# Pre-loading five semaphores and shifting every wait on them in the K/V projection loop and the running-max loop

A Trainium2 kernel in raw Bass, reviewed for correctness before it was run.

## The reference

~~~python
import numpy as np
import jax
import jax.numpy as jnp
def _softmax(x, axis=-1):
    return jax.nn.softmax(x, axis=axis)
def _gelu(x):
    return jax.nn.gelu(x, approximate=True)
def _silu(x):
    return jax.nn.silu(x)
def _sigmoid(x):
    return jax.nn.sigmoid(x)
def _layernorm(x, axis=-1, eps=1e-05):
    m = jnp.mean(x, axis=axis, keepdims=True)
    v = jnp.var(x, axis=axis, keepdims=True)
    return (x - m) / jnp.sqrt(v + eps)
def _scatter_add(tgt, idx, src, axis=0):
    return tgt.at[idx].add(src)
def _segment_sum(src, seg, n):
    return jax.ops.segment_sum(src, seg, n)
kernel_name = 'mk_xattn_ffn_d1_seqx_r8_d71348'
def setup_inputs(seed: int=0):
    np.random.seed(seed)
    _w = jnp.asarray
    def _rec_inputs():
        import jax
        import jax.numpy as jnp
        _rk = jax.random.key(seed)
        x = -0.0002928 + 1 * jax.random.normal(jax.random.fold_in(_rk, 1), (1, 1024, 128), jnp.float32)
        _lenS = 1024 - jax.random.randint(jax.random.fold_in(_rk, 7), (1,), 0, max(1, 1024 // 4) + 1, jnp.int32)
        _lenS2 = 6404 - jax.random.randint(jax.random.fold_in(_rk, 8), (1,), 0, max(1, 6404 // 4) + 1, jnp.int32)
        _ctx_1024P = jax.random.normal(jax.random.fold_in(_rk, 11), (1, 16, 128), jnp.float32)
        _ctx_1024c = jax.random.dirichlet(jax.random.fold_in(_rk, 511), 0.3 * jnp.ones((16,), jnp.float32), (1, 6404))
        _ctx_1024t = jnp.einsum('bsk,bkd->bsd', _ctx_1024c, _ctx_1024P)
        _ctx_1024t = _ctx_1024t * jax.lax.rsqrt(jnp.mean(jnp.square(_ctx_1024t)) + 1e-12) * 0.953939
        ctx_1024 = -1.39393e-06 + 0.999914 * (_ctx_1024t + 0.3 * jax.random.normal(jax.random.fold_in(_rk, 611), (1, 6404, 128), jnp.float32))
        _validS = jnp.arange(1024)[None, :] < _lenS[:, None]
        _validS2 = jnp.arange(6404)[None, :] < _lenS2[:, None]
        _causal = jnp.tril(jnp.ones((1024, 1024), dtype=bool))
        mask_SxS2_bk1 = jnp.broadcast_to(_validS2[0:1, :], (1024, 6404))
        return (x, ctx_1024, mask_SxS2_bk1)
    x, ctx_1024, mask_SxS2_bk1 = _rec_inputs()
    def _L0_xattn_setup():
        import jax, jax.numpy as jnp
        import numpy as np
        B, S, D, H = (2, 256, 128, 16)
        HW = D // H
        MASK_FILL = -100000000.0
        key0 = jax.random.key(seed)
        ks = jax.random.split(key0, 12)
        inp = {'query': jax.random.normal(ks[0], (B, S, D), jnp.float32), 'key': jax.random.normal(ks[1], (B, S, D), jnp.float32), 'value': jax.random.normal(ks[2], (B, S, D), jnp.float32), 'mask': jax.random.randint(ks[3], (S, S), 0, 2).astype(jnp.bool_), 'Wq': jax.random.normal(ks[4], (H, HW, D), jnp.float32) * 0.02, 'bq': jnp.zeros((H, HW), jnp.float32), 'Wk': jax.random.normal(ks[5], (H, HW, D), jnp.float32) * 0.02, 'bk': jnp.zeros((H, HW), jnp.float32), 'Wv': jax.random.normal(ks[6], (H, HW, D), jnp.float32) * 0.02, 'bv': jnp.zeros((H, HW), jnp.float32), 'Wo': jax.random.normal(ks[7], (D, H, HW), jnp.float32) * 0.02, 'bo': jnp.zeros((D,), jnp.float32)}
        return inp
    _L0_xattn_all = _L0_xattn_setup()
    _L0_xattn_in = {k: v for k, v in _L0_xattn_all.items() if k in ('Wq', 'bq', 'Wk', 'bk', 'Wv', 'bv', 'Wo', 'bo')}
    del _L0_xattn_all
    def _L0_ffn_setup():
        import jax, jax.numpy as jnp
        import numpy as np
        H, I, E_ROUTED, TOP_K = (128, 352, 7, 2)
        B, S = (4, 256)
        def _expert(h, g, u, d):
            return jnp.einsum('...i,hi->...h', jax.nn.silu(h @ g.T) * (h @ u.T), d)
        key = jax.random.key(seed)
        ks = jax.random.split(key, 10)
        sc = 0.02
        return {'x': jax.random.normal(ks[0], (B, S, H), dtype=jnp.float32), 'sg': jax.random.normal(ks[1], (I, H), dtype=jnp.float32) * sc, 'su': jax.random.normal(ks[2], (I, H), dtype=jnp.float32) * sc, 'sd': jax.random.normal(ks[3], (H, I), dtype=jnp.float32) * sc, 'rg': jax.random.normal(ks[4], (E_ROUTED, I, H), dtype=jnp.float32) * sc, 'ru': jax.random.normal(ks[5], (E_ROUTED, I, H), dtype=jnp.float32) * sc, 'rd': jax.random.normal(ks[6], (E_ROUTED, H, I), dtype=jnp.float32) * sc, 'wr': jax.random.normal(ks[7], (E_ROUTED, H), dtype=jnp.float32) * sc, 'rb': jnp.zeros((E_ROUTED,), dtype=jnp.float32)}
    _L0_ffn_all = _L0_ffn_setup()
    _L0_ffn_in = {k: v for k, v in _L0_ffn_all.items() if k in ('sg', 'su', 'sd', 'rg', 'ru', 'rd', 'wr', 'rb')}
    del _L0_ffn_all
    return {'x': x, 'ctx_1024': ctx_1024, 'mask_SxS2_bk1': mask_SxS2_bk1, 'L0_xattn_Wq': _L0_xattn_in['Wq'], 'L0_xattn_bq': _L0_xattn_in['bq'], 'L0_xattn_Wk': _L0_xattn_in['Wk'], 'L0_xattn_bk': _L0_xattn_in['bk'], 'L0_xattn_Wv': _L0_xattn_in['Wv'], 'L0_xattn_bv': _L0_xattn_in['bv'], 'L0_xattn_Wo': _L0_xattn_in['Wo'], 'L0_xattn_bo': _L0_xattn_in['bo'], 'L0_ffn_sg': _L0_ffn_in['sg'], 'L0_ffn_su': _L0_ffn_in['su'], 'L0_ffn_sd': _L0_ffn_in['sd'], 'L0_ffn_rg': _L0_ffn_in['rg'], 'L0_ffn_ru': _L0_ffn_in['ru'], 'L0_ffn_rd': _L0_ffn_in['rd'], 'L0_ffn_wr': _L0_ffn_in['wr'], 'L0_ffn_rb': _L0_ffn_in['rb']}
def reference(x, ctx_1024, mask_SxS2_bk1, L0_xattn_Wq, L0_xattn_bq, L0_xattn_Wk, L0_xattn_bk, L0_xattn_Wv, L0_xattn_bv, L0_xattn_Wo, L0_xattn_bo, L0_ffn_sg, L0_ffn_su, L0_ffn_sd, L0_ffn_rg, L0_ffn_ru, L0_ffn_rd, L0_ffn_wr, L0_ffn_rb):
    import jax
    import jax.numpy as jnp
    def _L0_xattn_ref(query, key, value, mask, Wq, bq, Wk, bk, Wv, bv, Wo, bo):
        import jax, jax.numpy as jnp
        import numpy as np
        B, S, D, H = (2, 256, 128, 16)
        HW = D // H
        MASK_FILL = -100000000.0
        q = jnp.einsum('bsd,hwd->bhsw', query, Wq) + bq[:, None, :]
        k = jnp.einsum('btd,hwd->bhtw', key, Wk) + bk[:, None, :]
        v = jnp.einsum('btd,hwd->bhtw', value, Wv) + bv[:, None, :]
        logits = jnp.einsum('bhsw,bhtw->bhst', q, k)
        logits = jnp.where(mask, MASK_FILL, logits)
        score = jax.nn.softmax(logits, axis=-1)
        attn = jnp.einsum('bhst,bhtw->bhsw', score, v) / jnp.sqrt(jnp.float32(HW))
        out = jnp.einsum('bhsw,ohw->bso', attn, Wo) + bo
        return out
    def _L0_ffn_ref(x, sg, su, sd, rg, ru, rd, wr, rb):
        import jax, jax.numpy as jnp
        import numpy as np
        H, I, E_ROUTED, TOP_K = (128, 352, 7, 2)
        B, S = (4, 256)
        def _expert(h, g, u, d):
            return jnp.einsum('...i,hi->...h', jax.nn.silu(h @ g.T) * (h @ u.T), d)
        shared_out = _expert(x, sg, su, sd)
        logits = x @ wr.T + rb
        probs = jax.nn.softmax(logits, axis=-1)
        scores, idx = jax.lax.top_k(probs, TOP_K)
        scores = scores / scores.sum(axis=-1, keepdims=True)
        w = jnp.sum(scores[..., None] * jax.nn.one_hot(idx, E_ROUTED, dtype=x.dtype), axis=-2)
        out = shared_out
        for e in range(E_ROUTED):
            out = out + w[..., e:e + 1] * _expert(x, rg[e], ru[e], rd[e])
        return out
    x = x + _L0_xattn_ref(_layernorm(x, axis=-1), ctx_1024, ctx_1024, mask_SxS2_bk1, L0_xattn_Wq, L0_xattn_bq, L0_xattn_Wk, L0_xattn_bk, L0_xattn_Wv, L0_xattn_bv, L0_xattn_Wo, L0_xattn_bo)
    x = x + _L0_ffn_ref(_layernorm(x, axis=-1), L0_ffn_sg, L0_ffn_su, L0_ffn_sd, L0_ffn_rg, L0_ffn_ru, L0_ffn_rd, L0_ffn_wr, L0_ffn_rb)
    return x
_drawn_inputs = setup_inputs
def setup_inputs(seed=0):
    import zlib
    import numpy as np
    out = dict(_drawn_inputs(seed))
    spreads = {'L0_xattn_bq': (0.0, 0.8),
     'L0_xattn_bk': (0.0, 0.8),
     'L0_xattn_bv': (0.0, 0.8),
     'L0_xattn_bo': (0.0, 0.1),
     'L0_ffn_rb': (0.0, 0.8)}
    factors = {'ctx_1024': 7.0,
     'L0_xattn_Wq': 8.0,
     'L0_xattn_Wk': 8.0,
     'L0_xattn_Wv': 6.277,
     'L0_xattn_Wo': 4.663,
     'L0_ffn_sg': 5.295,
     'L0_ffn_su': 4.881,
     'L0_ffn_sd': 4.889,
     'L0_ffn_rg': 8.0,
     'L0_ffn_ru': 8.0,
     'L0_ffn_rd': 8.0,
     'L0_ffn_wr': 8.0}
    for name, (base, spread) in spreads.items():
        noise = np.random.default_rng([zlib.crc32(name.encode()), seed]).standard_normal(out[name].shape)
        drawn = base * np.exp(spread * noise) if base else spread * noise
        out[name] = jnp.asarray(drawn.astype(out[name].dtype))
    for name, factor in factors.items():
        out[name] = (out[name] * factor).astype(out[name].dtype)
    return out
~~~

## The kernel before

This version passed the check below.

Parts that the change does not touch are left out, as marked.

~~~python
from contextlib import ExitStack
import concourse.bass as bass
from concourse import mybir
F32 = mybir.dt.float32
BF16 = mybir.dt.bfloat16
I32 = mybir.dt.int32
U8 = mybir.dt.uint8
ALU = mybir.AluOpType
ACT = mybir.ActivationFunctionType
AX = mybir.AxisListType.X
P = 128
KT = 128
BLK = 2 * KT
HW = 8
PARTS = 3
Q_TERM = (0, 1, 2, 0, 1, 0)
K_TERM = (0, 0, 0, 1, 1, 2)
MASK_ROW = len(Q_TERM) * HW
MAX_ROW = MASK_ROW + 1
ROWS = MAX_ROW + PARTS
HALF = 64
BIG = float(2.0 ** 100)
FLOOR = -1.0e9
def padded_keys(T):
    return -(-T // BLK) * BLK
def xattn_moe(nc, x, ctxT, mask, wqT, bq, wkT, bk, wvT, bv, woT, bo, gu, dn, wrT, rb, out, T):
    S, D = x.shape
    QT = S // P
    QC = S // 512
    TP = ctxT.shape[1]
    NB = TP // BLK
    NT = TP // KT
    H = D // HW
    NP = H // 2
    STAGES = NP + 2
    E, _, I2 = gu.shape
    I = I2 // 2
    ER = E - 1
    ICH = [(o, min(P, I - o)) for o in range(0, I, P)]
    NI = len(ICH)
    assert D == P and QC == 2 and QT == 8 and H == 16 and NI == 3 and E % 2 == 0
    k_scr = nc.dram_tensor("k_scr", (H, MAX_ROW, TP), BF16, kind="Internal").ap()
    v_scr = nc.dram_tensor("v_scr", (NT, KT, H * (HW + 1)), F32, kind="Internal").ap()
    q_scr = nc.dram_tensor("q_scr", (PARTS, D, S), BF16, kind="Internal").ap()
    m_scr = nc.dram_tensor("m_scr", (NP, PARTS, 2 * QT, P), BF16, kind="Internal").ap()
    with ExitStack() as ctx:
        def sb(name, shape, dt=F32):
            return ctx.enter_context(nc.sbuf_tensor(name, shape, dt))
        def sem(name):
            return ctx.enter_context(nc.semaphore(name))
        PS = ctx.enter_context(nc.psum_tensor("PS", [P, 8, 512], F32))
        SM = 4
        OB = 6
# ... lines 54 to 136 left out
        k_mm = sem("k_mm")
        v_mm = sem("v_mm")
        k_split = sem("k_split")
        v_evac = sem("v_evac")
        v_stored = sem("v_stored")
        k_stored = sem("k_stored")
        ring_in = [sem("ring_in0"), sem("ring_in1")]
# ... lines 144 to 149 left out
        max_init = sem("max_init")
        max_fold = sem("max_fold")
        max_split = sem("max_split")
        max_stored = sem("max_stored")
        max_in = sem("max_in")
        o_evac = sem("o_evac")
        w_in = [sem("w_in0"), sem("w_in1")]
        gu_ready = sem("gu_ready")
        silu_done = sem("silu_done")
        hid_done = sem("hid_done")
        w_copied = sem("w_copied")
        y_ready = sem("y_ready")
        y_used = sem("y_used")
        out_done = sem("out_done")
        N_CONST = 13
        N_SMALL = 10
        def pair_slice(L):
            if L < 2:
                return slice(L, L + 3, 2), None, 0
            if L < NP:
                return slice(L - 2, L + 1, 2), 0, 1
            return slice(L - 4, L - 1, 2), 1, None
        V_XN1 = 8
        V_QPARTS = 13
        V_AND = 26
        V_OR = 28
        V_FLAG = 31
        V_MROW = 32
        V_CSUM = 42
        V_NORM = 49
        V_ATT = 56
        V_ATT_T = 57
        V_XN2 = 66
        V_XN2_T = 67
        V_GAP = 80
        def block_of(it, first):
            return nc.s_assert_within(it + first, 0, NB - 1, skip_runtime_bounds_check_because="it < NB - first")
        block = ctx.enter_context(nc.Block())
        @block.sync
        def _(sp):
            sp.dma_start(x_sb[:, :, :], x.rearrange("(t p) d -> p t d", p=P)).then_inc(x_in, 16)
            for t in range(QT):
                sp.dma_start(mask_sb[:, t, :], mask[t * P:(t + 1) * P, :]).then_inc(mask_in[t], 16)
                if t == QT // 2 - 1:
                    sp.dma_start(ctx_all[:, :], ctxT).then_inc(ctx_in, 16)
            sp.wait_ge(dve_step, V_QPARTS)
            sp.dma_start(q_scr.rearrange("j r q -> r j q"), q_parts[:, :, :]).then_inc(q_stored, 16)
            sp.wait_ge(q_stored, 16)
            q_src = q_scr.rearrange("j (p h w) q -> j h w p q", h=2, w=HW)
            for h in range(2):
                for t, j in enumerate(Q_TERM):
                    r0 = h * HALF + t * HW
                    sp.dma_start(q_st[r0:r0 + HW, :, :], q_src[j, h]).then_inc(q_stacked, 16)
            sp.wait_ge(dve_step, V_MROW)
            sp.dma_start(k_scr[:, MASK_ROW, :].rearrange("h (t k) -> t h k", k=KT),
                         mrow_bf[:, :].unsqueeze(1).to_broadcast([NT, H, KT])).then_inc(mrow_stored, 16)
            sp.wait_ge(ctl_ready, 1)
            first = sp.value_load(ctl[0:1, 0:1], min_val=0, max_val=NB - 1)
            nblk = sp.value_load(ctl[0:1, 2:3], min_val=1, max_val=NB)
            with sp.Fori(0, nblk) as it:
                blk = block_of(it, first)
                sp.wait_ge(v_evac, it + 1)
                sp.dma_start(v_scr[bass.ds(blk * 2, 2), :, :].rearrange("t k n -> k t n"),
                             v_blk[:, :, :, :].rearrange("p t h w -> p t (h w)")).then_inc(v_stored, 16)
                sp.wait_ge(k_split, it * 5 + 5)
                for t, j in enumerate(K_TERM):
                    sp.dma_start(k_scr[:, t * HW:(t + 1) * HW, bass.ds(blk * BLK, BLK)],
                                 k_parts[:, j, bass.ds(blk * BLK, BLK)]).then_inc(k_stored, 16)
            k_src = k_scr.rearrange("(p h) r k -> h r p k", h=2)
            for L in range(STAGES):
                pairs, exp_at, _ = pair_slice(L)
                s = max(L - 2, 0)
                with sp.Fori(0, nblk) as it:
                    blk = block_of(it, first)
                    g2 = sp.snap((it + nblk * L) * 2)
                    for b in range(2):
                        sp.wait_ge(tile_done, g2 + (b + 1))
                        for h in range(2):
                            sp.dma_start(k_ring[h * HALF:h * HALF + MAX_ROW, b, :, :],
                                         k_src[h, :, pairs, bass.ds(blk * BLK + b * KT, KT)]) \
                                .then_inc(ring_in[b], 16)
                        n0 = s * 2 * (HW + 1)
                        sp.dma_start(v_ring[:, b, :],
                                     v_scr[bass.ds(blk * 2 + b, 1), :, n0:n0 + 2 * (HW + 1)]
                                     .rearrange("t k n -> k (t n)")).then_inc(ring_in[b], 16)
            def load_expert(e, b):
                sp.dma_start(w_gu[:, b, :], gu[bass.ds(e, 1), :, :].rearrange("e d i -> d (e i)")) \
                    .then_inc(w_in[b], 16)
                sp.dma_start(w_dn[:, b, 0:2, :],
                             dn[bass.ds(e, 1), 0:2 * P, :].rearrange("e (c i) o -> i (e c) o", i=P)) \
                    .then_inc(w_in[b], 16)
                sp.dma_start(w_dn[0:ICH[2][1], b, 2, :],
                             dn[bass.ds(e, 1), 2 * P:I, :].rearrange("e i o -> i (e o)")).then_inc(w_in[b], 16)
            load_expert(0, 0)
            load_expert(1, 1)
            with sp.Fori(0, E // 2 - 1) as i:
                for b in range(2):
                    sp.wait_ge(y_ready, i * 4 + (2 * b + 2 + 2))
                    load_expert(i * 2 + (2 + b), b)
            out_v = out.rearrange("a (t p) d -> p (a t) d", p=P)
            for c in range(QC):
                sp.wait_ge(y_used, 2 * (E - 1) + c + 1 + 2)
                sp.dma_start(out_v[:, 4 * c:4 * c + 4, :], acc[:, 4 * c:4 * c + 4, :]).then_inc(out_done, 16)
            sp.wait_ge(out_done, 16 * QC)
        @block.gpsimd
        def _(pool):
            made = 0
            def const(ins):
                nonlocal made
                made += 1
                ins.then_inc(consts, 1)
            const(nc.gpsimd.memset(ident[:, :], 0.0))
            const(nc.gpsimd.memset(neg_ident[:, :], 0.0))
            pool.wait_ge(consts, 2)
            const(nc.gpsimd.affine_select(out=ident[:, :], in_=ident[:, :], compare_op=ALU.not_equal, fill=1.0,
                                          base=0, pattern=[[-1, P]], channel_multiplier=1))
            const(nc.gpsimd.affine_select(out=neg_ident[:, :], in_=neg_ident[:, :], compare_op=ALU.not_equal,
                                          fill=-BIG, base=0, pattern=[[-1, P]], channel_multiplier=1))
            const(nc.gpsimd.memset(ones_f[:, :], 1.0))
            const(nc.gpsimd.memset(ones_b[:, :], 1.0))
            const(nc.gpsimd.memset(zeros_b[:, :], 0.0))
            const(nc.gpsimd.memset(q_rows[:, :], 0.0))
            const(nc.gpsimd.memset(v_blk[:, :, :, :], 1.0))
            const(nc.gpsimd.iota(blk_idx[:, :], pattern=[[1, NB]], base=-(NB - 1), channel_multiplier=0))
            const(nc.gpsimd.iota(e_rank[:, :], pattern=[[-1, ER]], base=ER, channel_multiplier=0))
            const(nc.gpsimd.memset(k_ring[:, :, :, :], -1.0))
            pool.wait_ge(consts, N_CONST - 1)
            const(nc.gpsimd.memset(q_rows[0:1, :], 1.0))
            assert made == N_CONST
            pool.wait_ge(consts, N_CONST)
            for h in range(2):
                r0 = h * HALF + MASK_ROW
                pool.dma_start(q_st[r0:r0 + 1 + PARTS, :, :],
                               q_rows[:, :].unsqueeze(1).to_broadcast([1 + PARTS, NP, S])).then_inc(q_rows_in, 16)
            pool.wait_ge(csum_done, 1)
            pool.wait_ge(ctl_ready, 1)
            first = pool.value_load(ctl[0:1, 0:1], min_val=0, max_val=NB - 1)
            mixed = pool.value_load(ctl[0:1, 1:2], min_val=0, max_val=1)
            nblk = pool.value_load(ctl[0:1, 2:3], min_val=1, max_val=NB)
            with pool.Fori(0, nblk) as it:
                blk = block_of(it, first)
                pool.wait_ge(v_mm, it)
                nc.gpsimd.tensor_copy(ctx_blk[:, :], ctx_all[:, bass.ds(blk * BLK, BLK)]).then_inc(ctx_copied, 1)
            pool.wait_ge(k_stored, nblk * (16 * len(K_TERM)))
            pool.wait_ge(v_stored, nblk * 16)
            pool.wait_ge(mrow_stored, 16)
            pool.sem_inc(tile_done, 2)
            for L in range(STAGES):
                with pool.If(mixed > 0):
                    with pool.Fori(0, nblk) as it:
                        blk = block_of(it, first)
                        g2 = pool.snap((it + nblk * L) * 2)
                        for b in range(2):
                            pool.wait_ge(tile_done, g2 + (b + 1))
                            nc.gpsimd.tensor_copy(m_ring[:, b, :, :],
                                                  mask_sb[:, :, bass.ds(blk * BLK + b * KT, KT)]) \
                                .then_inc(mask_tile, 1)
                if L < NP:
                    pool.wait_ge(max_split, 5 * (L + 1))
                    for b in range(4):
                        pool.dma_start(m_scr[L, :, :, 32 * b:32 * b + 32].rearrange("j c q -> c j q"),
                                       max_p[32 * b:32 * b + 2 * QT, :, :]).then_inc(max_stored, 16)
                    pool.wait_ge(max_stored, 64 * (L + 1))
                    for h in range(2):
                        r0 = h * HALF + MAX_ROW
                        pool.dma_start(q_st[r0:r0 + PARTS, L, :],
                                       m_scr[L, :, h * QT:(h + 1) * QT, :].rearrange("j t q -> j (t q)")) \
                            .then_inc(max_in, 16)
        @block.scalar
        def _(act):
            for dst, src in ((wq_sb[:, :], wqT), (bq_sb[:, :], bq), (wk_sb[:, :], wkT), (bk_sb[:, :], bk),
                             (wv_sb[:, :], wvT), (wo_sb[:, :], woT), (wr_sb[:, :], wrT),
                             (bv_sb[:, :], bv.to_broadcast([P, D])), (bo_sb[:, :], bo.to_broadcast([P, D])),
                             (rb_sb[:, :], rb.to_broadcast([P, ER]))):
                act.dma_start(dst, src).then_inc(small_in, 16)
            act.sem_inc(exp_done, 2)
            done = 0
            def step(ins):
                nonlocal done
                done += 1
                ins.then_inc(act_step, 1)
            def std_dev(v_at):
                act.wait_ge(dve_step, v_at)
                step(nc.scalar.activation(st8[:, 3, :], st8[:, 2, :], ACT.Sqrt))
            std_dev(V_XN1 - 2)
            for c in range(QC):
                act.wait_ge(pe_step, c + 1)
                step(nc.scalar.activation(xnT[:, c * 512:(c + 1) * 512], PS[:, c, :], ACT.Copy))
            act.wait_ge(ctx_in, 16)
            nc.scalar.activation(ctx_all[:, :], ctx_all[:, :], ACT.Copy, accum_out=csum[:, :]).then_inc(csum_done, 1)
            act.wait_ge(dve_step, V_AND)
            act.wait_ge(q_stored, 16)
            step(nc.scalar.activation(flags_bf[:, 0, :], mask_and[:, :].bitcast(U8), ACT.Copy))
            act.wait_ge(ctl_ready, 1)
            nblk = act.value_load(ctl[0:1, 2:3], min_val=1, max_val=NB)
            act.wait_ge(consts, N_CONST)
            with act.Fori(0, nblk) as it:
                act.wait_ge(v_mm, it + 1)
                act.wait_ge(v_stored, it * 16)
                nc.scalar.activation(v_blk[:, :, :, 0:HW],
                                     PS[:, 1, 0:2 * D].rearrange("p (t h w) -> p t h w", t=2, w=HW),
                                     ACT.Copy).then_inc(v_evac, 1)
            for L in range(2, STAGES):
                s = L - 2
                with act.Fori(0, nblk) as it:
                    g = act.snap(it + nblk * L)
                    e4 = act.snap((it + nblk * s) * 4)
                    for b in range(2):
                        act.wait_ge(tile_done, g * 2 + (b + 1))
                        for h in range(2):
                            act.wait_ge(sc_ready, e4 + (2 * b + h + 1))
                            nc.scalar.activation(prob[:, b, h, :],
                                                 PS[:, 2 * h:2 * h + 2, :].rearrange("p c q -> p (c q)"),
                                                 ACT.Exp).then_inc(exp_done, 1)
                act.wait_ge(tile_done, nblk * (2 * (L + 1)) + 2)
                nc.scalar.activation(o_sb[:, s, :], PS[:, OB + s % 2, :], ACT.Copy).then_inc(o_evac, 1)
            act.wait_ge(pe_step, 17)
            step(nc.scalar.activation(xnT[:, 0:512], PS[:, 0, :], ACT.Copy))
            std_dev(V_XN2 - 2)
            act.wait_ge(pe_step, 20)
            step(nc.scalar.activation(xnT[:, 0:512], PS[:, 0, :], ACT.Copy))
            act.wait_ge(dve_step, V_GAP)
            step(nc.scalar.activation(rs[:, 3, :], rs[:, 2, :], ACT.Exp))
            assert done == 8, done
            with act.Fori(0, E // 2) as i:
                for b in range(2):
                    for c in range(QC):
                        for ic, (_, n) in enumerate(ICH):
                            k = 6 * b + 3 * c + ic
                            act.wait_ge(gu_ready, i * 12 + (k + 1))
                            nc.scalar.activation(sg[0:n, k % 2, :], PS[0:n, k % 2, :], ACT.Silu) \
                                .then_inc(silu_done, 1)
        @block.tensor
        def _(pe):
            done = 0
            def step(ins):
                nonlocal done
                done += 1
                ins.then_inc(pe_step, 1)
            def transpose_tiles(src, c, bank):
                for j in range(4):
                    last = nc.tensor.transpose(PS[:, bank, j * P:(j + 1) * P], src[:, 4 * c + j, :], ident[:, :])
                step(last)
            pe.sem_inc(y_ready, 2)
            pe.wait_ge(consts, N_CONST)
            pe.wait_ge(dve_step, V_XN1)
            for c in range(QC):
                transpose_tiles(tmp_b, c, c)
            pe.wait_ge(small_in, 16 * N_SMALL)
            for c in range(QC):
                pe.wait_ge(act_step, 2 + c)
                step(nc.tensor.matmul(PS[:, 2 + c, :], wq_sb[:, :], xnT[:, c * 512:(c + 1) * 512],
                                      start=True, stop=True))
            pe.wait_ge(act_step, 4)
            pe.wait_ge(dve_step, V_OR)
            with pe.Fori(0, NT) as t:
                for a in range(2):
                    nc.tensor.matmul(PS[:, 4, bass.ds(t + a * NT, 1)], flags_bf[:, a, bass.ds(t * KT, KT)],
                                     ones_b[:, :], start=True, stop=True)
            pe.drain().then_inc(pe_step, 1)
            done += 1
            pe.wait_ge(dve_step, V_FLAG)
            step(nc.tensor.transpose(PS[0:NT, 6, 0:P], flag[:, 0, :], ident[:, :]))
            step(nc.tensor.matmul(PS[0:1, 5, 0:2 * NT], ones_f[:, :], flag[:, 1:3, :].rearrange("p a t -> p (a t)"),
                                  start=True, stop=True))
            pe.wait_ge(ctl_ready, 1)
            mixed = pe.value_load(ctl[0:1, 1:2], min_val=0, max_val=1)
            nblk = pe.value_load(ctl[0:1, 2:3], min_val=1, max_val=NB)
            with pe.Fori(0, nblk) as it:
                pe.wait_ge(ctx_copied, it + 1)
                pe.wait_ge(k_split, it * 5)
                nc.tensor.matmul(PS[:, 0, 0:BLK], wk_sb[:, :], ctx_blk[:, :], start=True, stop=True) \
                    .then_inc(k_mm, 1)
                pe.wait_ge(v_evac, it)
                for t in range(2):
                    last = nc.tensor.matmul(PS[:, 1, t * D:(t + 1) * D], ctx_blk[:, t * KT:(t + 1) * KT],
                                            wv_sb[:, :], start=True, stop=True)
                last.then_inc(v_mm, 1)
            pe.wait_ge(k_split, nblk * 5)
            pe.wait_ge(v_evac, nblk)
            pe.wait_ge(q_stacked, 16 * 2 * len(Q_TERM))
            pe.wait_ge(q_rows_in, 32)
            def attention_blocks(L, masked):
                _, exp_at, max_at = pair_slice(L)
                s = L - 2
                def head_scores(e4, b):
                    for h in range(2):
                        pe.wait_ge(exp_done, e4 + (2 * b + h + 1))
                        r = slice(h * HALF, h * HALF + ROWS)
                        for c in range(QC):
                            last = nc.tensor.matmul(PS[:, 2 * h + c, :], k_ring[r, b, exp_at, :],
                                                    q_st[r, s, c * 512:(c + 1) * 512],
                                                    start=True, stop=not masked)
                            if masked:
                                for j in range(4):
                                    last = nc.tensor.matmul(PS[:, 2 * h + c, j * P:(j + 1) * P],
                                                            m_ring[:, b, 4 * c + j, :], neg_ident[:, :],
                                                            start=False, stop=j == 3)
                        last.then_inc(sc_ready, 1)
                def max_units(u8, b, ends_tile):
                    for u in range(4):
                        g, h = divmod(u, 2)
                        pe.wait_ge(max_done, u8 + (4 * b + u + 1))
                        r = slice(h * HALF, h * HALF + ROWS)
                        for j in range(4):
                            t = 4 * g + j
                            last = nc.tensor.matmul(PS[:, SM + u % 2, j * KT:(j + 1) * KT],
                                                    q_st[r, L, t * P:(t + 1) * P], k_ring[r, b, max_at, :],
                                                    start=True, stop=not masked)
                            if masked:
                                last = nc.tensor.matmul(PS[:, SM + u % 2, j * KT:(j + 1) * KT],
                                                        neg_ident[:, :], m_ring[:, b, t, :],
                                                        start=False, stop=True)
                        last.then_inc(sm_ready, 1)
                    if ends_tile:
                        pe.wait_ge(sm_ready, u8 + (4 * b + 4))
                        pe.sem_inc(tile_done, 1)
                def weighted_values(e4, b):
                    pe.wait_ge(exp_done, e4 + (2 * b + 2 + 2))
# ... lines 469 to 474 left out
                    last.then_inc(tile_done, 1)
                with pe.Fori(0, nblk) as it:
                    g = pe.snap(it + nblk * L)
                    u8 = pe.snap(g * 8)
                    if exp_at is not None:
                        e4 = pe.snap((it + nblk * s) * 4)
                    for b in range(2):
                        pe.wait_ge(ring_in[b], g * 48 + 48)
# ... lines 483 to 543 left out
                                                hid[0:n, c, ic, t * P:(t + 1) * P], w_dn[0:n, b, ic, :],
                                                start=ic == 0, stop=ic == NI - 1)
                last.then_inc(y_ready, 1)
            with pe.Fori(0, E // 2) as i:
                pe.wait_ge(w_in[0], i * 48 + 48)
                gate_up(i, 0, 0)
                gate_up(i, 0, 1)
                down(i, 0, 0)
                pe.wait_ge(w_in[1], i * 48 + 48)
                gate_up(i, 1, 0)
                down(i, 0, 1)
                gate_up(i, 1, 1)
                down(i, 1, 0)
                down(i, 1, 1)
        @block.vector
        def _(dve):
            done = 0
            def step(ins, wait=True):
                nonlocal done
                done += 1
                ins.then_inc(dve_step, 1)
                if wait:
                    dve.wait_ge(dve_step, done)
            def per_tile(v):
                return v.unsqueeze(2).to_broadcast([P, QT, D])
            def mark(value):
                assert done == value, (done, value)
            def layernorm(src, root):
                step(nc.vector.tensor_reduce(st8[:, 0, :], src[:, :, :], AX, ALU.add))
                step(nc.vector.tensor_scalar(st8[:, 1, :], st8[:, 0, :], -1.0 / D, None, ALU.mult))
                step(nc.vector.tensor_tensor(tmp_b[:, :, :], src[:, :, :], per_tile(st8[:, 1, :]), ALU.add))
                step(nc.vector.tensor_tensor(tmp_a[:, :, :], tmp_b[:, :, :], tmp_b[:, :, :], ALU.mult))
                step(nc.vector.tensor_reduce(st8[:, 0, :], tmp_a[:, :, :], AX, ALU.add))
                step(nc.vector.tensor_scalar(st8[:, 2, :], st8[:, 0, :], 1.0 / D, 1e-5, ALU.mult, ALU.add))
                dve.wait_ge(act_step, root)
                step(nc.vector.reciprocal(st8[:, 4, :], st8[:, 3, :]))
                step(nc.vector.tensor_tensor(tmp_b[:, :, :], tmp_b[:, :, :], per_tile(st8[:, 4, :]), ALU.mult))
            dve.wait_ge(x_in, 16)
            layernorm(x_sb, 1)
            mark(V_XN1)
            dve.wait_ge(small_in, 16 * N_SMALL)
            dve.wait_ge(pe_step, 4)
            q32 = tmp_b[:, :, :].rearrange("p t d -> p (t d)")
            rest = tmp_a[:, :, :].rearrange("p t d -> p (t d)")
            step(nc.vector.tensor_scalar(q32, PS[:, 2:4, :].rearrange("p c q -> p (c q)"), bq_sb[:, :], None, ALU.add))
            step(nc.vector.tensor_copy(q_parts[:, 0, :], q32))
            step(nc.vector.tensor_tensor(rest, q32, q_parts[:, 0, :], ALU.subtract))
            step(nc.vector.tensor_copy(q_parts[:, 1, :], rest))
            step(nc.vector.tensor_tensor(q_parts[:, 2, :], rest, q_parts[:, 1, :], ALU.subtract))
            mark(V_QPARTS)
            words = [mask_sb[:, t, :].bitcast(I32) for t in range(QT)]
            dve.wait_ge(mask_in[0], 16)
            for t in range(1, QT):
                dve.wait_ge(mask_in[t], 16)
                step(nc.vector.tensor_tensor(mask_and[:, :], words[0] if t == 1 else mask_and[:, :], words[t],
                                             ALU.bitwise_and))
                if t == QT - 1:
                    mark(V_AND)
                step(nc.vector.tensor_tensor(mask_or[:, :], words[0] if t == 1 else mask_or[:, :], words[t],
                                             ALU.bitwise_or))
            step(nc.vector.tensor_copy(flags_bf[:, 1, :], mask_or[:, :].bitcast(U8)))
            mark(V_OR)
            dve.wait_ge(pe_step, 5)
            step(nc.vector.tensor_scalar(flag[:, 0, :], PS[:, 4, 0:NT], P - 0.5, None, ALU.is_ge))
            step(nc.vector.tensor_scalar(flag[:, 1, :], flag[:, 0, :], -1.0, 1.0, ALU.mult, ALU.add))
            step(nc.vector.scalar_tensor_tensor(flag[:, 2, :], PS[:, 4, NT:2 * NT], 0.5, flag[:, 0, :],
                                                ALU.is_ge, ALU.subtract))
            mark(V_FLAG)
            dve.wait_ge(pe_step, 7)
            step(nc.vector.tensor_scalar(mrow_bf[:, :], PS[0:NT, 6, 0:KT], -BIG, None, ALU.mult))
            mark(V_MROW)
            dve.wait_ge(consts, N_CONST)
            step(nc.vector.tensor_reduce(row[:, 0, :], PS[0:1, 5, 0:2 * NT].rearrange("p (n t) -> p n t", t=2),
                                         AX, ALU.max))
            step(nc.vector.tensor_copy(blk_idx_f[:, :], blk_idx[:, :]))
            step(nc.vector.scalar_tensor_tensor(row[:, 1, 0:NB], row[:, 0, 0:NB], 0.5, blk_idx_f[:, :],
                                                ALU.is_ge, ALU.mult))
            step(nc.vector.tensor_reduce(row[:, 2, 0:1], row[:, 1, 0:NB], AX, ALU.min))
            step(nc.vector.tensor_scalar(ctl[:, 0:1], row[:, 2, 0:1], float(NB - 1), None, ALU.add))
            step(nc.vector.tensor_reduce(row[:, 3, 0:1], row[:, 0, NB:2 * NB], AX, ALU.max))
            step(nc.vector.tensor_scalar(ctl[:, 2:3], row[:, 2, 0:1], -1.0, 1.0, ALU.mult, ALU.add))
            nc.vector.tensor_scalar(ctl[:, 1:2], row[:, 3, 0:1], 0.5, None, ALU.is_ge).then_inc(ctl_ready, 1)
            step(nc.vector.tensor_tensor(acc[:, :, :], x_sb[:, :, :],
                                         bo_sb[:, :].unsqueeze(1).to_broadcast([P, QT, D]), ALU.add))
            step(nc.vector.tensor_copy(e_rank_f[:, :], e_rank[:, :]))
            dve.wait_ge(csum_done, 1)
            step(nc.vector.tensor_copy(csum_b[:, :], csum[:, :].to_broadcast([P, P])))
            mark(V_CSUM)
            dve.wait_ge(ctl_ready, 1)
            first = dve.value_load(ctl[0:1, 0:1], min_val=0, max_val=NB - 1)
            nblk = dve.value_load(ctl[0:1, 2:3], min_val=1, max_val=NB)
            with dve.Fori(0, nblk) as it:
                blk = block_of(it, first)
                it5 = dve.snap(it * 5)
                cols = bass.ds(blk * BLK, BLK)
                dve.wait_ge(k_mm, it + 1)
                nc.vector.tensor_scalar(k32[:, :], PS[:, 0, 0:BLK], bk_sb[:, :], None, ALU.add).then_inc(k_split, 1)
                dve.wait_ge(k_split, it5 + 1)
                nc.vector.tensor_copy(k_parts[:, 0, cols], k32[:, :]).then_inc(k_split, 1)
                dve.wait_ge(k_split, it5 + 2)
                nc.vector.tensor_tensor(kr1[:, :], k32[:, :], k_parts[:, 0, cols], ALU.subtract).then_inc(k_split, 1)
                dve.wait_ge(k_split, it5 + 3)
                nc.vector.tensor_copy(k_parts[:, 1, cols], kr1[:, :]).then_inc(k_split, 1)
                dve.wait_ge(k_split, it5 + 4)
                nc.vector.tensor_tensor(k_parts[:, 2, cols], kr1[:, :], k_parts[:, 1, cols], ALU.subtract) \
                    .then_inc(k_split, 1)
            nc.vector.memset(maxT[:, :], 0.0).then_inc(max_init, 1)
            nc.vector.memset(run_max[:, :], FLOOR).then_inc(max_init, 1)
            dve.sem_inc(max_done, 2)
            for L in range(NP):
                if L:
                    nc.vector.memset(run_max[:, 0:2 * QT], FLOOR).then_inc(max_init, 1)
                dve.wait_ge(max_init, 2 + L)
                with dve.Fori(0, nblk) as it:
                    g = dve.snap(it + nblk * L)
                    u8 = dve.snap(g * 8)
                    dve.wait_ge(max_fold, g * 2)
                    for b in range(2):
                        for u in range(4):
                            qg, h = divmod(u, 2)
                            dve.wait_ge(sm_ready, u8 + (4 * b + u + 1))
                            n0 = h * QT + 4 * qg
                            nc.vector.tensor_reduce(tile_max[:, b, n0:n0 + 4],
                                                    PS[:, SM + u % 2, :].rearrange("p (t k) -> p t k", k=KT),
                                                    AX, ALU.max).then_inc(max_done, 1)
                    dve.wait_ge(max_done, u8 + 8 + 2)
                    nc.vector.tensor_tensor(tile_max[:, 0, :], tile_max[:, 0, :], tile_max[:, 1, :], ALU.max) \
                        .then_inc(max_fold, 1)
                    dve.wait_ge(max_fold, g * 2 + 1)
                    nc.vector.tensor_tensor(run_max[:, 0:2 * QT], run_max[:, 0:2 * QT], tile_max[:, 0, :], ALU.max) \
                        .then_inc(max_fold, 1)
                dve.wait_ge(max_fold, nblk * (2 * (L + 1)))
                nc.vector.transpose(maxT[:, :], run_max[:, :]).then_inc(max_split, 1)
                dve.wait_ge(max_split, 5 * L + 1)
                if L:
                    dve.wait_ge(max_stored, 64 * L)
                nc.vector.tensor_copy(max_p[:, 0, :], maxT[:, :]).then_inc(max_split, 1)
                dve.wait_ge(max_split, 5 * L + 2)
                nc.vector.tensor_tensor(max_r[:, :], maxT[:, :], max_p[:, 0, :], ALU.subtract).then_inc(max_split, 1)
                dve.wait_ge(max_split, 5 * L + 3)
                nc.vector.tensor_copy(max_p[:, 1, :], max_r[:, :]).then_inc(max_split, 1)
                dve.wait_ge(max_split, 5 * L + 4)
                nc.vector.tensor_tensor(max_p[:, 2, :], max_r[:, :], max_p[:, 1, :], ALU.subtract) \
                    .then_inc(max_split, 1)
            dve.wait_ge(pe_step, 15)
            o_t = PS[:, :, :].rearrange("p s (n r) -> p (s n) r", r=32)
            step(nc.vector.tensor_scalar(none_l[:, :], o_t[:, :, HW], 0.0, None, ALU.is_equal))
            step(nc.vector.tensor_tensor(den[:, :], o_t[:, :, HW], none_l[:, :], ALU.add))
            step(nc.vector.reciprocal(den[:, :], den[:, :]))
            def heads_of(v, h, c):
                return v[:, 4 * c:4 * c + 4, :].rearrange("p j (s h w) -> p s j h w", h=2, w=HW)[:, :, :, h, :]
            def of_group(v, h, c):
                return v[:, :].rearrange("p (s j g) -> p s j g", s=NP, g=4)[:, :, :, 2 * h + c] \
                    .unsqueeze(3).to_broadcast([P, NP, 4, HW])
            for h in range(2):
                for c in range(QC):
                    step(nc.vector.tensor_tensor(
                        heads_of(tmp_a, h, c),
                        PS[:, :, :].rearrange("p s (j g r) -> p s j g r", j=4, r=32)[:, :, :, 2 * h + c, 0:HW],
                        of_group(den, h, c), ALU.mult))
            mark(V_NORM)
            dve.wait_ge(pe_step, 16)
            step(nc.vector.tensor_scalar(csum_b[:, :], PS[:, 0, 0:D], 1.0 / T, None, ALU.mult))
            for h in range(2):
                for c in range(QC):
                    step(nc.vector.tensor_tensor(
                        heads_of(tmp_b, h, c), of_group(none_l, h, c),
                        csum_b[:, :].rearrange("p (s h w) -> p s h w", h=2, w=HW)[:, :, h, :]
                        .unsqueeze(2).to_broadcast([P, NP, 4, HW]), ALU.mult))
# ... lines 713 to 754 left out
            step(nc.vector.memset(w_all[:, 0, :], 1.0))
            dve.sem_inc(hid_done, 2)
            dve.sem_inc(y_used, 2)
            with dve.Fori(0, E // 2) as i:
                dve.wait_ge(y_used, i * 4 + 2)
# ... lines 760 to 785 left out
def kernel(**inputs):
# ... lines 787 to 792 left out
    S, D = x.shape
    T = a["ctx_1024"].shape[1]
    front = padded_keys(T) - T
    I = a[ff + "sg"].shape[0]
# ... lines 797 to 812 left out
    args = {n: nc.dram_tensor(f"in_{n}", v.shape, mybir.dt.from_np(v.dtype), kind="ExternalInput").ap()
            for n, v in arrays.items()}
    out = nc.dram_tensor("out", (1, S, D), F32, kind="ExternalOutput").ap()
# ... lines 816 to 819 left out
~~~

## The change

The change gives `v_stored`, `v_evac`, `v_mm`, `k_split` and `max_fold` a starting credit, added with `sem_inc` by the engine that owns each semaphore. Every wait on them rises by the same credit. First-trip waits such as `it * 16`, `it * 5` or `g * 2` then ask for a positive count instead of zero, as `tile_done`, `exp_done`, `max_done` and `y_ready` already do. Data flow, buffers and arithmetic stay as they were.

~~~diff
--- before.py
+++ after.py
@@ -186,8 +186,9 @@
             return nc.s_assert_within(it + first, 0, NB - 1, skip_runtime_bounds_check_because="it < NB - first")
         block = ctx.enter_context(nc.Block())
         @block.sync
         def _(sp):
+            sp.sem_inc(v_stored, 16)
             sp.dma_start(x_sb[:, :, :], x.rearrange("(t p) d -> p t d", p=P)).then_inc(x_in, 16)
             for t in range(QT):
                 sp.dma_start(mask_sb[:, t, :], mask[t * P:(t + 1) * P, :]).then_inc(mask_in[t], 16)
                 if t == QT // 2 - 1:
@@ -207,12 +208,12 @@
             first = sp.value_load(ctl[0:1, 0:1], min_val=0, max_val=NB - 1)
             nblk = sp.value_load(ctl[0:1, 2:3], min_val=1, max_val=NB)
             with sp.Fori(0, nblk) as it:
                 blk = block_of(it, first)
-                sp.wait_ge(v_evac, it + 1)
+                sp.wait_ge(v_evac, it + 2)
                 sp.dma_start(v_scr[bass.ds(blk * 2, 2), :, :].rearrange("t k n -> k t n"),
                              v_blk[:, :, :, :].rearrange("p t h w -> p t (h w)")).then_inc(v_stored, 16)
-                sp.wait_ge(k_split, it * 5 + 5)
+                sp.wait_ge(k_split, it * 5 + (5 + 5))
                 for t, j in enumerate(K_TERM):
                     sp.dma_start(k_scr[:, t * HW:(t + 1) * HW, bass.ds(blk * BLK, BLK)],
                                  k_parts[:, j, bass.ds(blk * BLK, BLK)]).then_inc(k_stored, 16)
             k_src = k_scr.rearrange("(p h) r k -> h r p k", h=2)
@@ -287,12 +288,12 @@
             mixed = pool.value_load(ctl[0:1, 1:2], min_val=0, max_val=1)
             nblk = pool.value_load(ctl[0:1, 2:3], min_val=1, max_val=NB)
             with pool.Fori(0, nblk) as it:
                 blk = block_of(it, first)
-                pool.wait_ge(v_mm, it)
+                pool.wait_ge(v_mm, it + 1)
                 nc.gpsimd.tensor_copy(ctx_blk[:, :], ctx_all[:, bass.ds(blk * BLK, BLK)]).then_inc(ctx_copied, 1)
             pool.wait_ge(k_stored, nblk * (16 * len(K_TERM)))
-            pool.wait_ge(v_stored, nblk * 16)
+            pool.wait_ge(v_stored, nblk * 16 + 16)
             pool.wait_ge(mrow_stored, 16)
             pool.sem_inc(tile_done, 2)
             for L in range(STAGES):
                 with pool.If(mixed > 0):
@@ -322,8 +323,9 @@
                              (bv_sb[:, :], bv.to_broadcast([P, D])), (bo_sb[:, :], bo.to_broadcast([P, D])),
                              (rb_sb[:, :], rb.to_broadcast([P, ER]))):
                 act.dma_start(dst, src).then_inc(small_in, 16)
             act.sem_inc(exp_done, 2)
+            act.sem_inc(v_evac, 1)
             done = 0
             def step(ins):
                 nonlocal done
                 done += 1
@@ -343,10 +345,10 @@
             act.wait_ge(ctl_ready, 1)
             nblk = act.value_load(ctl[0:1, 2:3], min_val=1, max_val=NB)
             act.wait_ge(consts, N_CONST)
             with act.Fori(0, nblk) as it:
-                act.wait_ge(v_mm, it + 1)
-                act.wait_ge(v_stored, it * 16)
+                act.wait_ge(v_mm, it + 2)
+                act.wait_ge(v_stored, it * 16 + 16)
                 nc.scalar.activation(v_blk[:, :, :, 0:HW],
                                      PS[:, 1, 0:2 * D].rearrange("p (t h w) -> p t h w", t=2, w=HW),
                                      ACT.Copy).then_inc(v_evac, 1)
             for L in range(2, STAGES):
@@ -390,8 +392,9 @@
                 for j in range(4):
                     last = nc.tensor.transpose(PS[:, bank, j * P:(j + 1) * P], src[:, 4 * c + j, :], ident[:, :])
                 step(last)
             pe.sem_inc(y_ready, 2)
+            pe.sem_inc(v_mm, 1)
             pe.wait_ge(consts, N_CONST)
             pe.wait_ge(dve_step, V_XN1)
             for c in range(QC):
                 transpose_tiles(tmp_b, c, c)
@@ -416,18 +419,18 @@
             mixed = pe.value_load(ctl[0:1, 1:2], min_val=0, max_val=1)
             nblk = pe.value_load(ctl[0:1, 2:3], min_val=1, max_val=NB)
             with pe.Fori(0, nblk) as it:
                 pe.wait_ge(ctx_copied, it + 1)
-                pe.wait_ge(k_split, it * 5)
+                pe.wait_ge(k_split, it * 5 + 5)
                 nc.tensor.matmul(PS[:, 0, 0:BLK], wk_sb[:, :], ctx_blk[:, :], start=True, stop=True) \
                     .then_inc(k_mm, 1)
-                pe.wait_ge(v_evac, it)
+                pe.wait_ge(v_evac, it + 1)
                 for t in range(2):
                     last = nc.tensor.matmul(PS[:, 1, t * D:(t + 1) * D], ctx_blk[:, t * KT:(t + 1) * KT],
                                             wv_sb[:, :], start=True, stop=True)
                 last.then_inc(v_mm, 1)
-            pe.wait_ge(k_split, nblk * 5)
-            pe.wait_ge(v_evac, nblk)
+            pe.wait_ge(k_split, nblk * 5 + 5)
+            pe.wait_ge(v_evac, nblk + 1)
             pe.wait_ge(q_stacked, 16 * 2 * len(Q_TERM))
             pe.wait_ge(q_rows_in, 32)
             def attention_blocks(L, masked):
                 _, exp_at, max_at = pair_slice(L)
@@ -577,8 +580,9 @@
                 step(nc.vector.tensor_scalar(st8[:, 2, :], st8[:, 0, :], 1.0 / D, 1e-5, ALU.mult, ALU.add))
                 dve.wait_ge(act_step, root)
                 step(nc.vector.reciprocal(st8[:, 4, :], st8[:, 3, :]))
                 step(nc.vector.tensor_tensor(tmp_b[:, :, :], tmp_b[:, :, :], per_tile(st8[:, 4, :]), ALU.mult))
+            dve.sem_inc(k_split, 5)
             dve.wait_ge(x_in, 16)
             layernorm(x_sb, 1)
             mark(V_XN1)
             dve.wait_ge(small_in, 16 * N_SMALL)
@@ -633,9 +637,9 @@
             first = dve.value_load(ctl[0:1, 0:1], min_val=0, max_val=NB - 1)
             nblk = dve.value_load(ctl[0:1, 2:3], min_val=1, max_val=NB)
             with dve.Fori(0, nblk) as it:
                 blk = block_of(it, first)
-                it5 = dve.snap(it * 5)
+                it5 = dve.snap(it * 5 + 5)
                 cols = bass.ds(blk * BLK, BLK)
                 dve.wait_ge(k_mm, it + 1)
                 nc.vector.tensor_scalar(k32[:, :], PS[:, 0, 0:BLK], bk_sb[:, :], None, ALU.add).then_inc(k_split, 1)
                 dve.wait_ge(k_split, it5 + 1)
@@ -649,16 +653,17 @@
                     .then_inc(k_split, 1)
             nc.vector.memset(maxT[:, :], 0.0).then_inc(max_init, 1)
             nc.vector.memset(run_max[:, :], FLOOR).then_inc(max_init, 1)
             dve.sem_inc(max_done, 2)
+            dve.sem_inc(max_fold, 2)
             for L in range(NP):
                 if L:
                     nc.vector.memset(run_max[:, 0:2 * QT], FLOOR).then_inc(max_init, 1)
                 dve.wait_ge(max_init, 2 + L)
                 with dve.Fori(0, nblk) as it:
                     g = dve.snap(it + nblk * L)
                     u8 = dve.snap(g * 8)
-                    dve.wait_ge(max_fold, g * 2)
+                    dve.wait_ge(max_fold, g * 2 + 2)
                     for b in range(2):
                         for u in range(4):
                             qg, h = divmod(u, 2)
                             dve.wait_ge(sm_ready, u8 + (4 * b + u + 1))
@@ -668,12 +673,12 @@
                                                     AX, ALU.max).then_inc(max_done, 1)
                     dve.wait_ge(max_done, u8 + 8 + 2)
                     nc.vector.tensor_tensor(tile_max[:, 0, :], tile_max[:, 0, :], tile_max[:, 1, :], ALU.max) \
                         .then_inc(max_fold, 1)
-                    dve.wait_ge(max_fold, g * 2 + 1)
+                    dve.wait_ge(max_fold, g * 2 + (1 + 2))
                     nc.vector.tensor_tensor(run_max[:, 0:2 * QT], run_max[:, 0:2 * QT], tile_max[:, 0, :], ALU.max) \
                         .then_inc(max_fold, 1)
-                dve.wait_ge(max_fold, nblk * (2 * (L + 1)))
+                dve.wait_ge(max_fold, nblk * (2 * (L + 1)) + 2)
                 nc.vector.transpose(maxT[:, :], run_max[:, :]).then_inc(max_split, 1)
                 dve.wait_ge(max_split, 5 * L + 1)
                 if L:
                     dve.wait_ge(max_stored, 64 * L)
~~~

## The check

The check is the build for the chip, then a run in the instruction-level simulator with its race detector on. The run must end, and the outputs must be finite and agree with the reference within bounds. The ways it can end:

A. it passes
B. a data race: two accesses to the same memory (SBUF, PSUM or DRAM) that nothing orders, a PSUM bank conflict among them
C. a semaphore race: a wait that different increments can meet, or an increment or clear that is not ordered with a wait and can change what the wait sees
D. deadlock or hang: instructions wait on each other for ever, whether the build finds the cycle, the simulator stops, or the run times out
E. NaN or inf turns up in an output or on the way
F. wrong values: finite, but they differ from the reference by more than the check allows
G. a read of memory that was never written or still holds another tile's data, or an access out of bounds
H. the build refuses the kernel: no space, an operand or instruction that the hardware rules do not allow, or a check of the builder such as low-precision accumulation
I. the chip stops the program with an error

## The review, before the run

The change touches only semaphore counts, so the main risk is a credit whose waits were not all moved, or a credit that lets a wait pass one trip early. Each semaphore is traced below with NB = 26 (6404 keys padded to 6656, blocks of 256).

**`v_mm`, credit 1 from PE.**
- The gpsimd loop waits `it + 1` before it overwrites `ctx_blk`. Trip 0 needs the credit alone, and trip 1 needs 2, which is the credit plus the last V matmul of trip 0.
- ScalarE waits `it + 2`, so trip 0 needs the real matmul. PE cannot post the next `v_mm` until `v_evac` reaches `it + 2`.

**`v_evac`, credit 1 from ScalarE.**
- PE waits `it + 1` before writing bank 1, so trip 1 needs the trip 0 activation.
- SP waits `it + 2` before storing `v_blk`, so it always sees this trip's activation.
- The final PE wait is `nblk + 1`.

**`k_split`, credit 5 from VectorE.**
- `it5 = dve.snap(it * 5 + 5)` shifts the four inner waits `it5 + 1` to `it5 + 4` together.
- PE waits `it * 5 + 5` before reusing bank 0. On trip 1 that is 10, the credit plus five splits.
- SP waits `it * 5 + (5 + 5)` before reading `k_parts`. The final PE wait is `nblk * 5 + 5`.

**`v_stored`, credit 16 from SP.**
- ScalarE waits `it * 16 + 16` before rewriting `v_blk`. Trip 0 is met by the credit, and trip 1 needs 32, the credit plus all 16 of store 0.
- Store 1 is issued only after `v_evac` reaches 3, which follows ScalarE's wait for 32. Only one store is in flight, so partial counts of two DMAs cannot mix.
- gpsimd waits `nblk * 16 + 16` before it releases `tile_done`.

**`max_fold`, credit 2 from VectorE, used there only in the shown code.**
- The loop head waits `g * 2 + 2`, the second fold `g * 2 + (1 + 2)`, and the end of a stage `nblk * (2 * (L + 1)) + 2`.
- With nblk = 26, stage 0 ends at 54. Stage 1 starts at g = 26 and waits 54. The counts agree.

**Deadlock.** Each credit comes before any wait that depends on it. `v_mm` and `k_split` are raised ahead of the first waits of PE and VectorE. `v_evac` follows the constant DMA issues. `v_stored` is SP's first instruction. `max_fold` sits before the `L` loop. No credit waits on its own consumer.

**First-trip ordering.** The credits carry no data dependency, but neither did the old waits for zero. Banks 0 and 1 are free because PE already passed `pe.wait_ge(act_step, 4)`. `v_blk` is covered by the `consts` wait, and `ctx_all` by `csum_done`.

**Semaphore ordering.** Each credit precedes the later increments in one program order: PE, ScalarE or VectorE for four of them, and SP before its own DMA for `v_stored`. The existing `pe.sem_inc(y_ready, 2)` and `act.sem_inc(exp_done, 2)` are the same pattern.

**Step counters and ranges.** `sem_inc` is not counted by `step`, so `mark` and `assert done == 8` hold. The changed counts stay small, with `v_stored` at most 432.

**Least trust.** `sp.sem_inc(v_stored, 16)` is the only credit on a semaphore that DMAs raise. The Trainium skill's DMA page ("DMA: Bandwidth & Descriptors") advises a dedicated semaphore that is zero at its first DMA use. Here it is 16 at that point. The arithmetic keeps multiples of 16 and the order is fixed, so only an explicit tool check would object. A second doubt is a wait on one of these five in lines that are not shown. Those lines cover, among other things, allocation, the attention inner loop and the FFN, where these semaphores have no evident role.

Shapes, dtypes, addresses and numerics are unchanged from the version that passed.

Chances: A 87%, B 2%, C 4%, D 2%, E 0.5%, F 1%, G 0.5%, H 2%, I 1%.

Forecast: A

## The result

The version passed the check.

## Which parts matter

Each of these was run through the same check:

- the change without its part at lines 190 to 214 (from `sp.dma_start(x_sb[:, :, :], x.rearrange("(t p) d -> p t d", p=P)).then`) of the kernel before: read memory that it had not written, or went out of bounds ("RuntimeError: Attempt to read data for sbuf tensor k_parts (id: 12) accessed memory that's uninitialized")
- the change without its part at lines 420 to 429 (from `pe.wait_ge(k_split, it * 5)`) of the kernel before: failed with a data race ("PsumBankConflict: PSUM bank conflict (core 0): PE WRITE(PS) and the earlier DVE READ(PS) both use PSUM bank 0, partitions 0-31, and nothing orders them: the earlier instruction is DVE instruction #44 and engine PE is only synchronized with DVE instructions through #40. Two engines may not access one 2048-byte PSUM bank within the same 32-partition quadrant at the same time, reads included and whether or not their bytes overlap (here partitions 0-127 on DVE and 0-127 on PE): the bank is one single-ported RAM per partition and the hardware does not arbitra")
- the change without its part at lines 653 to 675 (from `for L in range(NP):`) of the kernel before: passed the check

## Why

The change keeps the ordering of the kernel before it. Each of five semaphores starts higher by a fixed credit, and every wait on it shown in the change rises by the same credit. A wait that used to need n real increments still needs n. The parts depend on each other, and two of the three runs with a part left out show what a half-made shift does.

**`k_split` and `k_parts`.** VectorE adds 5 before any split, with `dve.sem_inc(k_split, 5)`. SP waits `it * 5 + (5 + 5)` before it reads `k_parts`, so on trip 0 it needs 10: the credit plus the five splits of that trip. Without the SP part the wait stayed at `it * 5 + 5`, which the credit alone meets on trip 0. That run failed with an uninitialised read of `k_parts`, the tensor this wait protects. The left-out part also held the `v_stored` credit and SP's `v_evac` shift, so the run does not test this wait alone.

**`k_split` and PSUM bank 0.** PE waits `it * 5 + 5` before `nc.tensor.matmul(PS[:, 0, 0:BLK], ...)`. On trip 1 it needs 10, so the trip 0 read of bank 0 into `k32` is finished. Without the PE part, trip 1 waited for 5, which the credit meets. The tool reported that nothing orders PE's write of bank 0 after the read by DVE instruction #44, with PE synchronised only through #40.

The numbers fit when datapath instructions are counted from 1.
- There are 32 steps up to `mark(V_MROW)`, then seven more.
- The 40th instruction is the one that raises `ctl_ready`.
- Three steps follow, up to `mark(V_CSUM)`.
- The 44th is therefore the trip 0 `tensor_scalar` into `k32`. PE had the order it got from `ctl_ready` and nothing from `k_split`.

**`v_evac` and bank 1.** The same left-out part also returned this PE wait to `it`. On trip 1 the credit would then meet it, and PE could overwrite bank 1 before ScalarE had read it. The run stopped on bank 0, so this second effect was not run on its own. In the full change the wait is `it + 1`, and trip 1 needs the credit plus one real activation.

**`v_stored` and `v_blk`.** SP adds 16 as its first instruction. ScalarE waits `it * 16 + 16` before it rewrites `v_blk`. SP issues the next store only after `wait_ge(v_evac, it + 2)`, which follows that ScalarE wait, so one store is in flight at a time. The total is `nblk * 16 + 16`, exactly what gpsimd waits for. With this credit alone missing, ScalarE would wait on trip 0 for 16, which only the first store can give, and SP would wait for `v_evac` to reach 2 before that store, so the two would wait for ever, by the counts; not run on its own.

**`v_mm` and `ctx_blk`.** gpsimd waits `it + 1` before its copy, and ScalarE waits `it + 2` before reading bank 1. PE adds the credit of 1. The gpsimd and ScalarE parts, VectorE's `k_split` parts and PE's `v_mm` credit were not left out one at a time, so their need rests on the counts.

**`max_fold`.** The change without its whole part there passed. That part holds the credit and all three shifted waits, so leaving it out restores the consistent form of the kernel before. This shift is therefore not needed to pass. A credit there with only some of the waits moved was not run.

The evidence does not settle whether starting from a credit gains anything in speed or safety. It shows only that the shifted counts pass, and that with the rest of the change in place the SP part and the part with PE's shifted waits are each needed as a whole.

## On a chip

The pass does not show how a chip treats `v_stored`, which stands at 16 when its first DMA increments it: the Trainium skill's page "DMA: Bandwidth & Descriptors" says that a DMA's semaphore must be dedicated and must be 0 at first DMA use, so the change departs from that rule. By the code one store is in flight at a time and the count is a multiple of 16 between stores, but no run on a chip is shown.

## The review in hindsight

The forecast of a pass was right. The deciding step was to trace each credit against all of its waits: "Trip 0 needs the credit alone, and trip 1 needs 2", and likewise for the PE and SP waits on `k_split`. The runs bear this out for two parts. Without the part with PE's raised waits the bank 0 conflict appears, and without the SP part `k_parts` is read before it is written.

The review placed least trust in the credit on `v_stored`, because DMAs raise that semaphore. The check raised no objection, which agrees with its argument that the arithmetic stays in multiples of 16 with one store in flight. The chip side of that doubt stays open.

Its worked stage boundary for `max_fold` uses 26 for `nblk`, which is the upper bound `NB`; the code loads `nblk` from `ctl` at run time. The conclusion does not suffer. A stage ends at `nblk * (2 * (L + 1)) + 2`, and the next begins with `g * 2 + 2` at `g = nblk * (L + 1)`, which are equal for any `nblk`.

There is no real flaw in the steps that decided the forecast.

## What to carry to other kernels

When a semaphore is given a starting credit, list every wait on it across all engines and raise each by that credit. A wait left at its old count can be met too early, here by one trip, which gave an uninitialised read in one run and a PSUM bank conflict in another. The pass is no leave to credit a semaphore that DMAs raise: the DMA page named above says it must be 0 at first DMA use. Work out the first two trips of each loop with numbers and name the real increment that each wait needs. Treat a credit and its waits as one unit: leaving out the whole `max_fold` shift passed, while leaving out only SP's share of the projection-loop shift, or only PE's shifted waits in it, failed.
